# Rework of the conditioning gather and diagonal build, the router's logit and routing transposes with the start-up schedule, and the shared expert's last down projection

A Trainium2 kernel in raw Bass, reviewed for correctness before it was run.

## The reference

~~~python
import numpy as np
import jax
import jax.numpy as jnp
def _softmax(x, axis=-1):
    return jax.nn.softmax(x, axis=axis)
def _gelu(x):
    return jax.nn.gelu(x, approximate=True)
def _silu(x):
    return jax.nn.silu(x)
def _sigmoid(x):
    return jax.nn.sigmoid(x)
def _layernorm(x, axis=-1, eps=1e-05):
    m = jnp.mean(x, axis=axis, keepdims=True)
    v = jnp.var(x, axis=axis, keepdims=True)
    return (x - m) / jnp.sqrt(v + eps)
def _scatter_add(tgt, idx, src, axis=0):
    return tgt.at[idx].add(src)
def _segment_sum(src, seg, n):
    return jax.ops.segment_sum(src, seg, n)
kernel_name = 'mk_adaln_ffn_d1_seqx_r8_192d27'
def setup_inputs(seed: int=0):
    np.random.seed(seed)
    _w = jnp.asarray
    def _rec_inputs():
        import jax
        import jax.numpy as jnp
        _rk = jax.random.key(seed)
        x = -7.109e-05 + 0.9999 * jax.random.normal(jax.random.fold_in(_rk, 1), (32, 32, 256), jnp.float32)
        _lenS = 32 - jax.random.randint(jax.random.fold_in(_rk, 7), (32,), 0, max(1, 32 // 4) + 1, jnp.int32)
        _lenS2 = 32 - jax.random.randint(jax.random.fold_in(_rk, 8), (32,), 0, max(1, 32 // 4) + 1, jnp.int32)
        itok_B_1_198 = jax.random.randint(jax.random.fold_in(_rk, 11), (32,), 1, 199, jnp.int32)
        return (x, itok_B_1_198)
    x, itok_B_1_198 = _rec_inputs()
    def _L0_cond_setup():
        import jax, jax.numpy as jnp
        import numpy as np
        B, C, T = (128, 32, 256)
        S, D = (200, 32)
        key = jax.random.key(seed)
        k1, k2, k3 = jax.random.split(key, 3)
        x = jax.random.normal(k1, (B, C, T), dtype=jnp.float32)
        conditions = jax.random.randint(k2, (B,), 0, S, dtype=jnp.int64)
        weights = jax.random.normal(k3, (S, C, D), dtype=jnp.float32) / jnp.sqrt(jnp.float32(C))
        return {'x': x, 'conditions': conditions, 'weights': weights}
    _L0_cond_all = _L0_cond_setup()
    _L0_cond_in = {k: v for k, v in _L0_cond_all.items() if k in ('weights',)}
    del _L0_cond_all
    def _L0_ffn_setup():
        import jax, jax.numpy as jnp
        import numpy as np
        H = 256
        E = 64
        I = 64
        SI = 64
        TOP_K = 8
        B, T = (2, 64)
        key = jax.random.key(seed)
        ks = jax.random.split(key, 8)
        s = 0.02
        return {'h': jax.random.normal(ks[0], (B, T, H), jnp.float32), 'gate_w': jax.random.normal(ks[1], (E, H), jnp.float32) * s, 'gu_w': jax.random.normal(ks[2], (E, 2 * I, H), jnp.float32) * s, 'dp_w': jax.random.normal(ks[3], (E, H, I), jnp.float32) * s, 'sh_gate_w': jax.random.normal(ks[4], (SI, H), jnp.float32) * s, 'sh_up_w': jax.random.normal(ks[5], (SI, H), jnp.float32) * s, 'sh_down_w': jax.random.normal(ks[6], (H, SI), jnp.float32) * s, 'sh_gate1_w': jax.random.normal(ks[7], (1, H), jnp.float32) * s}
    _L0_ffn_all = _L0_ffn_setup()
    _L0_ffn_in = {k: v for k, v in _L0_ffn_all.items() if k in ('gate_w', 'gu_w', 'dp_w', 'sh_gate_w', 'sh_up_w', 'sh_down_w', 'sh_gate1_w')}
    del _L0_ffn_all
    return {'x': x, 'itok_B_1_198': itok_B_1_198, 'L0_cond_weights': _L0_cond_in['weights'], 'L0_ffn_gate_w': _L0_ffn_in['gate_w'], 'L0_ffn_gu_w': _L0_ffn_in['gu_w'], 'L0_ffn_dp_w': _L0_ffn_in['dp_w'], 'L0_ffn_sh_gate_w': _L0_ffn_in['sh_gate_w'], 'L0_ffn_sh_up_w': _L0_ffn_in['sh_up_w'], 'L0_ffn_sh_down_w': _L0_ffn_in['sh_down_w'], 'L0_ffn_sh_gate1_w': _L0_ffn_in['sh_gate1_w']}
def reference(x, itok_B_1_198, L0_cond_weights, L0_ffn_gate_w, L0_ffn_gu_w, L0_ffn_dp_w, L0_ffn_sh_gate_w, L0_ffn_sh_up_w, L0_ffn_sh_down_w, L0_ffn_sh_gate1_w):
    import jax
    import jax.numpy as jnp
    def _L0_cond_ref(x, conditions, weights):
        import jax, jax.numpy as jnp
        import numpy as np
        B, C, T = (128, 32, 256)
        S, D = (200, 32)
        w = weights[conditions]
        return jnp.einsum('bct,bcd->bdt', x, w)
    def _L0_ffn_ref(h, gate_w, gu_w, dp_w, sh_gate_w, sh_up_w, sh_down_w, sh_gate1_w):
        import jax, jax.numpy as jnp
        import numpy as np
        H = 256
        E = 64
        I = 64
        SI = 64
        TOP_K = 8
        B, T = (2, 64)
        Bb, Tt, Hh = h.shape
        x = h.reshape(Bb * Tt, Hh)
        N = x.shape[0]
        logits = x @ gate_w.T
        topv, topi = jax.lax.top_k(logits, TOP_K)
        rw = jax.nn.softmax(topv.astype(jnp.float32), axis=-1).astype(x.dtype)
        W = jnp.zeros((N, E), x.dtype).at[jnp.arange(N)[:, None], topi].set(rw)
        gu = jnp.einsum('nh,eih->nei', x, gu_w)
        gate, up = (gu[..., :I], gu[..., I:])
        inter = jax.nn.silu(gate) * up
        inter_w = inter * W[:, :, None]
        out = jnp.einsum('nei,ehi->nh', inter_w, dp_w)
        sh_inter = jax.nn.silu(x @ sh_gate_w.T) * (x @ sh_up_w.T)
        sh_out = sh_inter @ sh_down_w.T
        sh_g = jax.nn.sigmoid(x @ sh_gate1_w.T)
        out = out + sh_g * sh_out
        return out.reshape(Bb, Tt, Hh)
    x = x + _L0_ffn_ref(_L0_cond_ref(x, itok_B_1_198, L0_cond_weights), L0_ffn_gate_w, L0_ffn_gu_w, L0_ffn_dp_w, L0_ffn_sh_gate_w, L0_ffn_sh_up_w, L0_ffn_sh_down_w, L0_ffn_sh_gate1_w)
    return x
_drawn_inputs = setup_inputs
def setup_inputs(seed=0):
    import zlib
    import numpy as np
    out = dict(_drawn_inputs(seed))
    spreads = {}
    factors = {'L0_cond_weights': 8.0,
     'L0_ffn_gate_w': 8.0,
     'L0_ffn_gu_w': 8.0,
     'L0_ffn_dp_w': 8.0,
     'L0_ffn_sh_gate_w': 8.0,
     'L0_ffn_sh_up_w': 8.0,
     'L0_ffn_sh_down_w': 8.0,
     'L0_ffn_sh_gate1_w': 8.0}
    for name, (base, spread) in spreads.items():
        noise = np.random.default_rng([zlib.crc32(name.encode()), seed]).standard_normal(out[name].shape)
        drawn = base * np.exp(spread * noise) if base else spread * noise
        out[name] = jnp.asarray(drawn.astype(out[name].dtype))
    for name, factor in factors.items():
        out[name] = (out[name] * factor).astype(out[name].dtype)
    return out
~~~

## The kernel before

This version passed the check below.

~~~python
from contextlib import ExitStack
import concourse.bass as bass
from concourse import mybir
BATCH, CHAN, TIME = 32, 32, 256
STATES, COND = 200, 32
TOKENS = BATCH * COND
HALF = TOKENS // 2
KC = TIME // 128
EXPERTS, INNER, TOP = 64, 64, 8
PAIRS = EXPERTS // 2
LOGITS = EXPERTS + 2
BLOCKS = TOKENS // 128
GROUPS = BATCH * CHAN // 128
SLOTS = 4
WARM_UP = 24
UNITS = 2 * PAIRS
def adaln_moe_kernel(nc, x, x_t, itok, cond_w, router_w, gu_w, dp_w, out_t):
    f32, f32r, i32 = mybir.dt.float32, mybir.dt.float32r, mybir.dt.int32
    ALU = mybir.AluOpType
    ACT = mybir.ActivationFunctionType
    AX = mybir.AxisListType
    routing_dram = nc.dram_tensor("routing_dram", (EXPERTS + 1, TOKENS), f32, kind="Internal").ap()
    ctx = ExitStack()
    with ctx:
        def sb(name, shape, dt=f32):
            return ctx.enter_context(nc.sbuf_tensor(name, shape, dt))
        def ps(name, shape, dt=f32):
            return ctx.enter_context(nc.psum_tensor(name, shape, dt))
        def sem(name):
            return ctx.enter_context(nc.semaphore(name))
        x_sb = sb("x_sb", [128, GROUPS, TIME])
        itok_sb = sb("itok_sb", [128, GROUPS], i32)
        chan_of_row = sb("chan_of_row", [128, 1])
        clamped = sb("clamped", [128, GROUPS])
        table_row = sb("table_row", [128, GROUPS], i32)
        gathered = sb("gathered", [128, GROUPS, COND])
        diag = sb("diag", [128, GROUPS, 128])
        h_hi = sb("h_hi", [128, KC, TOKENS], f32r)
        h_lo = sb("h_lo", [128, KC, TOKENS], f32r)
        rw_raw = sb("rw_raw", [128, KC, LOGITS])
        rw_hi = sb("rw_hi", [128, KC, LOGITS], f32r)
        rw_lo = sb("rw_lo", [128, KC, LOGITS], f32r)
        top8 = sb("top8", [128, BLOCKS, TOP])
        shifted = sb("shifted", [128, BLOCKS, 2, EXPERTS])
        small = sb("small", [128, 2, 4 * TOP + 4])
        denom = sb("denom", [128, 2, 8])
        recip = sb("recip", [128, 2, 8])
        route = sb("route", [128, BLOCKS, EXPERTS + 1])
        route_t = sb("route_t", [EXPERTS + 1, TOKENS])
        ident = sb("ident", [128, 128])
        gu_raw = sb("gu_raw", [128, 2, KC * 256])
        gu_hi = sb("gu_hi", [128, 2, KC * 256], f32r)
        gu_lo = sb("gu_lo", [128, 2, KC * 256], f32r)
        dp_raw = sb("dp_raw", [128, 2, TIME])
        dp_hi = sb("dp_hi", [128, 2, TIME], f32r)
        dp_lo = sb("dp_lo", [128, 2, TIME], f32r)
        route_bc = sb("route_bc", [128, 2, TOKENS])
        silu_sb = sb("silu_sb", [128, 2, HALF])
        inter = sb("inter", [128, SLOTS, HALF])
        inter_hi = sb("inter_hi", [128, SLOTS, HALF], f32r)
        inter_lo = sb("inter_lo", [128, SLOTS, HALF], f32r)
        xt_sb = sb("xt_sb", [128, KC, TOKENS])
        out_sb = sb("out_sb", [128, KC, TOKENS])
        acc = ps("acc", [128, KC * 2, HALF])
        gate_ps = ps("gate_ps", [128, 2, HALF])
        up_ps = ps("up_ps", [128, 2, HALF])
        itok_in = sem("itok_in")
        x_in = sem("x_in")
        rw_in = sem("rw_in")
        xt_in = sem("xt_in")
        gu_in = [sem(f"gu_in{s}") for s in range(2)]
        dp_in = [sem(f"dp_in{s}") for s in range(2)]
        route_in = [sem(f"route_in{s}") for s in range(2)]
        route_first_in = [[sem(f"route_first_in{s}{h}") for h in range(2)] for s in range(2)]
        chan_ready = sem("chan_ready")
        clamp_done = sem("clamp_done")
        table_row_ready = sem("table_row_ready")
        gather_in = [sem(f"gather_in{g}") for g in range(GROUPS)]
        diag_zero = sem("diag_zero")
        diag_ready = sem("diag_ready")
        ident_step = sem("ident_step")
        h_ps_ready = sem("h_ps_ready")
        h_hi_ready = sem("h_hi_ready")
        h_ready = sem("h_ready")
        rw_hi_ready = sem("rw_hi_ready")
        rw_ready = sem("rw_ready")
        logits_ready = sem("logits_ready")
        router_step = sem("router_step")
        shifted_ready = sem("shifted_ready")
        exp_ready = sem("exp_ready")
        route_ready = sem("route_ready")
        route_t_ps_ready = sem("route_t_ps_ready")
        route_t_ready = sem("route_t_ready")
        route_out = sem("route_out")
        gu_hi_ready = sem("gu_hi_ready")
        gu_ready = sem("gu_ready")
        dp_hi_ready = sem("dp_hi_ready")
        dp_ready = sem("dp_ready")
        gate_done = sem("gate_done")
        up_done = sem("up_done")
        silu_done = sem("silu_done")
        gated = sem("gated")
        weighted = sem("weighted")
        inter_hi_ready = sem("inter_hi_ready")
        inter_ready = sem("inter_ready")
        down_done = sem("down_done")
        acc_done = sem("acc_done")
        out_ready = sem("out_ready")
        stored = sem("stored")
        block = ctx.enter_context(nc.Block())
        @block.sync
        def _(sp):
            for j in range(2):
                sp.dma_start(itok_sb[32 * j:32 * j + 32, :], itok[j:j + 1, :].to_broadcast([32, GROUPS])
                             ).then_inc(itok_in, 16)
            sp.dma_start(x_sb[:, :, :], x.rearrange("(g p) t -> p g t", p=128)).then_inc(x_in, 16)
            sp.dma_start(rw_raw[:, :, :], router_w.rearrange("(k p) e -> p k e", p=128)).then_inc(rw_in, 16)
            def load_gu(p, s):
                sp.dma_start(gu_raw[:, s, :], gu_w[bass.ds(p, 1), :, :].rearrange("a p n -> (a p) n")
                             ).then_inc(gu_in[s], 16)
            def load_dp(p, s):
                sp.dma_start(dp_raw[:, s, :], dp_w[bass.ds(p, 1), :, :].rearrange("a p n -> (a p) n")
                             ).then_inc(dp_in[s], 16)
            load_gu(0, 0)
            load_gu(1, 1)
            load_dp(0, 0)
            load_dp(1, 1)
            sp.wait_ge(gu_ready, 1)
            load_gu(2, 0)
            sp.wait_ge(gu_ready, 2)
            load_gu(3, 1)
            sp.wait_ge(dp_ready, 1)
            load_dp(2, 0)
            def load_route(p, s, n, arrived):
                for e in range(2):
                    sp.dma_start(route_bc[64 * e:64 * e + 64, s, n],
                                 routing_dram[bass.ds(p * 2 + e, 1), n].to_broadcast([64, n.stop - n.start])
                                 ).then_inc(arrived, 16)
            for half in range(2):
                n = slice(half * HALF, (half + 1) * HALF)
                sp.wait_ge(route_t_ready, half + 1)
                sp.dma_start(routing_dram[:, n], route_t[:, n]).then_inc(route_out, 16)
                sp.wait_ge(route_out, 16 * half + 16)
                for p in range(2):
                    load_route(p, p, n, route_first_in[p][half])
            sp.dma_start(xt_sb[:, :, :], x_t.rearrange("(k p) n -> p k n", p=128)).then_inc(xt_in, 16)
            def refill_route(i, s):
                sp.wait_ge(weighted, i * 4 + (2 * s + 2))
                load_route(i * 2 + (s + 2), s, slice(0, TOKENS), route_in[s])
            def refill_gu(i, s):
                sp.wait_ge(gu_ready, i * 2 + (s + 3))
                load_gu(i * 2 + (s + 4), s)
            def refill_dp(i, s):
                sp.wait_ge(dp_ready, i * 2 + (s + 2))
                load_dp(i * 2 + (s + 3), 1 - s)
            last = PAIRS // 2 - 2
            with sp.Fori(0, last) as i:
                for s in range(2):
                    refill_route(i, s)
                    refill_gu(i, s)
                    refill_dp(i, s)
            refill_route(last, 0)
            refill_gu(last, 0)
            refill_dp(last, 0)
            refill_route(last, 1)
            refill_dp(last, 1)
            sp.wait_ge(weighted, UNITS - 2)
            sp.dma_start(route_bc[0:64, 0, :], routing_dram[EXPERTS:EXPERTS + 1, :].to_broadcast([64, TOKENS])
                         ).then_inc(route_in[0], 16)
            for n, (half, k) in enumerate([(0, 0), (0, 1), (1, 0), (1, 1)]):
                sp.wait_ge(out_ready, n + 1)
                sp.dma_start(out_t[k * 128:k * 128 + 128, half * HALF:(half + 1) * HALF],
                             out_sb[:, k, half * HALF:(half + 1) * HALF]).then_inc(stored, 16)
            sp.wait_ge(stored, 64)
        @block.gpsimd
        def _(pool):
            for j in range(4):
                pool.iota(chan_of_row[32 * j:32 * j + 32, :], pattern=[[0, 1]], base=0, channel_multiplier=1,
                          allow_small_or_imprecise_dtypes=True).then_inc(chan_ready, 1)
            pool.wait_ge(chan_ready, 4)
            pool.memset(ident[:, :], 0.0).then_inc(ident_step, 1)
            pool.wait_ge(ident_step, 1)
            pool.affine_select(out=ident[:, :], in_=ident[:, :], compare_op=ALU.not_equal, fill=1.0,
                               base=0, pattern=[[-1, 128]], channel_multiplier=1).then_inc(ident_step, 1)
            pool.wait_ge(table_row_ready, 1)
            for g in range(GROUPS):
                pool.indirect_dma_start(
                    out=gathered[:, g, :], out_offset=None, in_=cond_w,
                    in_offset=bass.IndirectOffsetOnAxis(ap=table_row[:, g:g + 1], axis=0),
                    bounds_check=STATES * CHAN - 1, oob_is_err=False).then_inc(gather_in[g], 16)
            def weight(i, j, first):
                s, half = j // 2, j % 2
                pool.wait_ge(gated, i * 4 + (j + 1))
                if first:
                    pool.wait_ge(route_first_in[s][half], 32)
                elif half == 0:
                    pool.wait_ge(route_in[s], i * 32)
                pool.tensor_tensor(inter[:, j, :], inter[:, j, :],
                                   route_bc[:, s, half * HALF:(half + 1) * HALF], ALU.mult
                                   ).then_inc(weighted, 1)
            for j in range(SLOTS):
                weight(0, j, True)
            with pool.Fori(1, PAIRS // 2) as i:
                for j in range(SLOTS):
                    weight(i, j, False)
            pool.wait_ge(route_in[0], 16 * PAIRS - 16)
            for half in range(2):
                pool.wait_ge(gated, UNITS + half + 1)
                pool.tensor_tensor(inter[0:64, half, :], inter[0:64, half, :],
                                   route_bc[0:64, 0, half * HALF:(half + 1) * HALF], ALU.mult
                                   ).then_inc(weighted, 1)
        @block.scalar
        def _(act):
            for j in range(2, 4):
                act.dma_start(itok_sb[32 * j:32 * j + 32, :], itok[j:j + 1, :].to_broadcast([32, GROUPS])
                              ).then_inc(itok_in, 16)
            act.wait_ge(rw_in, 16)
            act.activation(rw_hi[:, :, :], rw_raw[:, :, :], ACT.Copy).then_inc(rw_hi_ready, 1)
            def split_gu(i, s, first):
                act.wait_ge(gu_in[s], i * 16 + 16)
                if not first:
                    act.wait_ge(up_done, i * 4 + (2 * s - 2))
                act.activation(gu_hi[:, s, :], gu_raw[:, s, :], ACT.Copy).then_inc(gu_hi_ready, 1)
            def split_dp(i, s, first):
                act.wait_ge(dp_in[s], i * 16 + 16)
                if not first:
                    act.wait_ge(down_done, i * 4 + (2 * s - 2))
                act.activation(dp_hi[:, s, :], dp_raw[:, s, :], ACT.Copy).then_inc(dp_hi_ready, 1)
            def silu(i, j, first):
                act.wait_ge(gate_done, i * 4 + (j + 1))
                if not (first and j < 2):
                    act.wait_ge(gated, i * 4 + (j - 1))
                act.activation(silu_sb[:, j % 2, :], gate_ps[:, j % 2, :], ACT.Silu).then_inc(silu_done, 1)
            def inter_split(i, j, first):
                act.wait_ge(weighted, i * 4 + (j + 1))
                if not first:
                    act.wait_ge(down_done, i * 4 + (j - 3))
                act.activation(inter_hi[:, j % SLOTS, :], inter[:, j % SLOTS, :], ACT.Copy
                               ).then_inc(inter_hi_ready, 1)
            def h_split(half):
                for k in range(KC):
                    act.wait_ge(h_ps_ready, half + 1)
                    act.activation(h_hi[:, k, half * HALF:(half + 1) * HALF], acc[:, 2 * k + half, :], ACT.Copy
                                   ).then_inc(h_hi_ready, 1)
            def router_exp(half):
                act.wait_ge(shifted_ready, half + 1)
                act.activation(small[:, half, :], small[:, half, :], ACT.Exp).then_inc(exp_ready, 1)
                act.activation(shifted[:, 4 * half:4 * half + 4, :, :], shifted[:, 4 * half:4 * half + 4, :, :],
                               ACT.Exp).then_inc(exp_ready, 1)
            split_gu(0, 0, True)
            split_gu(0, 1, True)
            split_dp(0, 0, True)
            split_dp(0, 1, True)
            h_split(0)
            h_split(1)
            router_exp(0)
            router_exp(1)
            for j in range(SLOTS):
                silu(0, j, True)
            split_gu(1, 0, False)
            for j in range(3):
                inter_split(0, j, True)
            with act.Fori(1, PAIRS // 2) as i:
                for j in range(SLOTS):
                    silu(i, j, False)
                    if j == 0:
                        inter_split(i - 1, 3, False)
                        split_gu(i, 1, False)
                    if j == 1:
                        inter_split(i, 0, False)
                        split_dp(i, 0, False)
                    if j == 2:
                        inter_split(i, 1, False)
                        split_gu(i + 1, 0, False)
                    if j == 3:
                        inter_split(i, 2, False)
                        split_dp(i, 1, False)
            last = PAIRS // 2
            inter_split(last - 1, 3, False)
            for half in range(2):
                act.wait_ge(gate_done, UNITS + half + 1)
                act.wait_ge(gated, UNITS + half - 1)
                act.activation(silu_sb[0:64, half, :], gate_ps[0:64, half, :], ACT.Silu).then_inc(silu_done, 1)
                if half == 0:
                    split_dp(last, 0, False)
            for half in range(2):
                act.wait_ge(weighted, UNITS + half + 1)
                act.wait_ge(down_done, UNITS + half - 3)
                act.activation(inter_hi[0:64, half, :], inter[0:64, half, :], ACT.Copy).then_inc(inter_hi_ready, 1)
        @block.vector
        def _(dve):
            dve.memset(diag[:, :, :], 0.0).then_inc(diag_zero, 1)
            dve.wait_ge(itok_in, 64)
            dve.tensor_scalar(clamped[:, :], itok_sb[:, :], 0.0, float(STATES - 1), ALU.max, ALU.min
                              ).then_inc(clamp_done, 1)
            dve.wait_ge(clamp_done, 1)
            dve.wait_ge(chan_ready, 4)
            dve.tensor_scalar(table_row[:, :], clamped[:, :], float(CHAN), chan_of_row[:, 0:1], ALU.mult, ALU.add
                              ).then_inc(table_row_ready, 1)
            dve.wait_ge(rw_hi_ready, 1)
            dve.tensor_tensor(rw_lo[:, :, :], rw_raw[:, :, :], rw_hi[:, :, :].bitcast(f32), ALU.subtract
                              ).then_inc(rw_ready, 1)
            dve.wait_ge(diag_zero, 1)
            def fill_diag(g):
                dve.wait_ge(gather_in[g], 16)
                for j in range(4):
                    r = slice(32 * j, 32 * j + 32)
                    dve.tensor_copy(diag[r, g, 32 * j:32 * j + 32], gathered[r, g, :]).then_inc(diag_ready, 1)
            def h_split(half):
                hs = slice(half * HALF, (half + 1) * HALF)
                for k in range(KC):
                    dve.wait_ge(h_hi_ready, 2 * half + k + 1)
                    dve.tensor_tensor(h_lo[:, k, hs], acc[:, 2 * k + half, :], h_hi[:, k, hs].bitcast(f32),
                                      ALU.subtract).then_inc(h_ready, 1)
            def split_gu(i, s):
                dve.wait_ge(gu_hi_ready, i * 2 + (s + 1))
                dve.tensor_tensor(gu_lo[:, s, :], gu_raw[:, s, :], gu_hi[:, s, :].bitcast(f32), ALU.subtract
                                  ).then_inc(gu_ready, 1)
            def split_dp(i, s):
                dve.wait_ge(dp_hi_ready, i * 2 + (s + 1))
                dve.tensor_tensor(dp_lo[:, s, :], dp_raw[:, s, :], dp_hi[:, s, :].bitcast(f32), ALU.subtract
                                  ).then_inc(dp_ready, 1)
            def gate(i, j, first):
                dve.wait_ge(silu_done, i * 4 + (j + 1))
                dve.wait_ge(up_done, i * 4 + (j + 1))
                if not first:
                    dve.wait_ge(inter_ready, i * 4 + (j - 3))
                dve.tensor_tensor(inter[:, j, :], silu_sb[:, j % 2, :], up_ps[:, j % 2, :], ALU.mult
                                  ).then_inc(gated, 1)
            def inter_split(i, j):
                dve.wait_ge(inter_hi_ready, i * 4 + (j + 1))
                dve.tensor_tensor(inter_lo[:, j, :], inter[:, j, :], inter_hi[:, j, :].bitcast(f32), ALU.subtract
                                  ).then_inc(inter_ready, 1)
            steps = [0]
            def step(ins):
                steps[0] += 1
                ins.then_inc(router_step, 1)
            def router_shift(half):
                b4 = slice(4 * half, 4 * half + 4)
                logits = acc[:, half, 0:4 * LOGITS].rearrange("p (b e) -> p b e", b=4)
                dve.wait_ge(logits_ready, half + 1)
                for b in range(4):
                    step(dve.max(top8[:, 4 * half + b, :], logits[:, b, 0:EXPERTS]))
                step(dve.tensor_scalar(small[:, half, 4 * TOP:4 * TOP + 4], logits[:, :, EXPERTS], -1.0, None,
                                       ALU.mult))
                dve.wait_ge(router_step, steps[0] - 1)
                for b in range(4):
                    step(dve.match_replace(shifted[:, 4 * half + b, 1, :], top8[:, 4 * half + b, :],
                                           logits[:, b, 0:EXPERTS], -3.0e38))
                step(dve.tensor_tensor(small[:, half, 0:4 * TOP].rearrange("p (b e) -> p b e", b=4),
                                       top8[:, b4, :], top8[:, b4, 0:1].to_broadcast([128, 4, TOP]), ALU.subtract))
                step(dve.tensor_tensor(shifted[:, b4, 0, :], logits[:, :, 0:EXPERTS],
                                       top8[:, b4, 0:1].to_broadcast([128, 4, EXPERTS]), ALU.subtract))
                dve.wait_ge(router_step, steps[0])
                dve.tensor_tensor(shifted[:, b4, 1, :], shifted[:, b4, 1, :],
                                  top8[:, b4, 0:1].to_broadcast([128, 4, EXPERTS]), ALU.subtract
                                  ).then_inc(shifted_ready, 1)
            def router_normalise(half):
                b4 = slice(4 * half, 4 * half + 4)
                dve.wait_ge(exp_ready, 2 * half + 1)
                step(dve.tensor_reduce(denom[:, half, 0:4],
                                       small[:, half, 0:4 * TOP].rearrange("p (b e) -> p b e", b=4), AX.X, ALU.add))
                step(dve.tensor_scalar(denom[:, half, 4:8], small[:, half, 4 * TOP:4 * TOP + 4], 1.0, None, ALU.add))
                dve.wait_ge(router_step, steps[0])
                step(dve.reciprocal(recip[:, half, :], denom[:, half, :]))
                dve.wait_ge(exp_ready, 2 * half + 2)
                step(dve.tensor_tensor(route[:, b4, 0:EXPERTS], shifted[:, b4, 0, :], shifted[:, b4, 1, :],
                                       ALU.subtract))
                dve.wait_ge(router_step, steps[0])
                dve.tensor_copy(route[:, b4, EXPERTS], recip[:, half, 4:8]).then_inc(route_ready, 1)
                dve.tensor_tensor(route[:, b4, 0:EXPERTS], route[:, b4, 0:EXPERTS],
                                  recip[:, half, 0:4].rearrange("p (b e) -> p b e", e=1)
                                  .to_broadcast([128, 4, EXPERTS]), ALU.mult).then_inc(route_ready, 1)
            def route_t_copy(half):
                dve.wait_ge(route_t_ps_ready, half + 1)
                dve.tensor_copy(route_t[:, half * HALF:(half + 1) * HALF], acc[0:EXPERTS + 1, 2 + half, :]
                                ).then_inc(route_t_ready, 1)
            split_gu(0, 0)
            for g in range(GROUPS // 2):
                fill_diag(g)
            split_gu(0, 1)
            for g in range(GROUPS // 2, GROUPS):
                fill_diag(g)
            h_split(0)
            h_split(1)
            split_dp(0, 0)
            split_dp(0, 1)
            router_shift(0)
            router_normalise(0)
            router_shift(1)
            route_t_copy(0)
            router_normalise(1)
            gate(0, 0, True)
            route_t_copy(1)
            gate(0, 1, True)
            gate(0, 2, True)
            gate(0, 3, True)
            split_gu(1, 0)
            for j in range(3):
                inter_split(0, j)
            with dve.Fori(1, PAIRS // 2) as i:
                for j in range(SLOTS):
                    gate(i, j, False)
                    if j == 0:
                        inter_split(i - 1, 3)
                        split_gu(i, 1)
                    if j == 1:
                        inter_split(i, 0)
                        split_dp(i, 0)
                    if j == 2:
                        inter_split(i, 1)
                        split_gu(i + 1, 0)
                    if j == 3:
                        inter_split(i, 2)
                        split_dp(i, 1)
            last = PAIRS // 2
            inter_split(last - 1, 3)
            for half in range(2):
                dve.wait_ge(silu_done, UNITS + half + 1)
                dve.wait_ge(inter_ready, UNITS + half - 3)
                dve.tensor_tensor(inter[0:64, half, :], silu_sb[0:64, half, :], gate_ps[64:128, half, :], ALU.mult
                                  ).then_inc(gated, 1)
                if half == 0:
                    split_dp(last, 0)
            for half in range(2):
                dve.wait_ge(inter_hi_ready, UNITS + half + 1)
                dve.tensor_tensor(inter_lo[0:64, half, :], inter[0:64, half, :],
                                  inter_hi[0:64, half, :].bitcast(f32), ALU.subtract).then_inc(inter_ready, 1)
            dve.wait_ge(xt_in, 16)
            for n, (half, k) in enumerate([(0, 0), (0, 1), (1, 0), (1, 1)]):
                hs = slice(half * HALF, (half + 1) * HALF)
                dve.wait_ge(acc_done, n + 1)
                dve.tensor_tensor(out_sb[:, k, hs], acc[:, 2 * k + half, :], xt_sb[:, k, hs], ALU.add
                                  ).then_inc(out_ready, 1)
        @block.tensor
        def _(pe):
            def passes(out, w_hi, w_lo, m_hi, m_lo, start, stop):
                pe.matmul(out, w_hi, m_hi, start=start, stop=False)
                pe.matmul(out, w_hi, m_lo, start=False, stop=False)
                return pe.matmul(out, w_lo, m_hi, start=False, stop=stop)
            def condition(half):
                for g in range(GROUPS // 2):
                    gg = half * (GROUPS // 2) + g
                    pe.wait_ge(diag_ready, 4 * gg + 4)
                    for k in range(KC):
                        mm = pe.matmul(acc[:, 2 * k + half, g * 128:g * 128 + 128],
                                       x_sb[:, gg, k * 128:k * 128 + 128], diag[:, gg, :], start=True, stop=True)
                mm.then_inc(h_ps_ready, 1)
            def logits(half):
                pe.wait_ge(h_ready, 2 * half + 2)
                for b in range(4):
                    n = slice((4 * half + b) * 128, (4 * half + b + 1) * 128)
                    for k in range(KC):
                        mm = passes(acc[:, half, b * LOGITS:(b + 1) * LOGITS], h_hi[:, k, n], h_lo[:, k, n],
                                    rw_hi[:, k, :], rw_lo[:, k, :], k == 0, k == KC - 1)
                mm.then_inc(logits_ready, 1)
            def route_transpose(half):
                pe.wait_ge(route_ready, 2 * half + 2)
                for b in range(4):
                    mm = pe.transpose(acc[0:EXPERTS + 1, 2 + half, b * 128:b * 128 + 128],
                                      route[:, 4 * half + b, :], ident[:, :])
                mm.then_inc(route_t_ps_ready, 1)
            def product(i, j, part, bank, done):
                s, half = j // 2, j % 2
                for k in range(KC):
                    w = slice(k * 256 + part * 128, k * 256 + part * 128 + 128)
                    n = slice(half * HALF, (half + 1) * HALF)
                    mm = passes(bank[:, half, :], gu_hi[:, s, w], gu_lo[:, s, w], h_hi[:, k, n], h_lo[:, k, n],
                                k == 0, k == KC - 1)
                mm.then_inc(done, 1)
            def gate_up(i, j, first):
                if j % 2 == 0:
                    pe.wait_ge(gu_ready, i * 2 + (j // 2 + 1))
                if not (first and j < 2):
                    pe.wait_ge(gated, i * 4 + (j - 1))
                product(i, j, 0, gate_ps, gate_done)
                product(i, j, 1, up_ps, up_done)
            def down(i, j, first):
                s, half = j // 2, j % 2
                if half == 0:
                    pe.wait_ge(dp_ready, i * 2 + (s + 1))
                pe.wait_ge(inter_ready, i * 4 + (j + 1))
                for k in range(KC):
                    w = slice(k * 128, k * 128 + 128)
                    mm = passes(acc[:, 2 * k + half, :], dp_hi[:, s, w], dp_lo[:, s, w],
                                inter_hi[:, j, :], inter_lo[:, j, :], first and s == 0, False)
                mm.then_inc(down_done, 1)
            pe.wait_ge(ident_step, 2)
            with pe.Fori(0, WARM_UP) as _:
                pe.matmul(gate_ps[:, 0, 0:128], ident[:, :], ident[:, :], start=True, stop=True)
            pe.wait_ge(x_in, 16)
            condition(0)
            condition(1)
            pe.wait_ge(rw_ready, 1)
            logits(0)
            logits(1)
            gate_up(0, 0, True)
            route_transpose(0)
            gate_up(0, 1, True)
            route_transpose(1)
            gate_up(0, 2, True)
            gate_up(0, 3, True)
            for j in range(SLOTS):
                gate_up(1, j, False)
                down(0, j, True)
            with pe.Fori(2, PAIRS // 2) as i:
                for j in range(SLOTS):
                    gate_up(i, j, False)
                    down(i - 1, j, False)
            last = PAIRS // 2
            pe.wait_ge(gu_ready, PAIRS + 1)
            for half in range(2):
                pe.wait_ge(gated, UNITS + half - 1)
                for k in range(KC):
                    w = slice(k * 256, k * 256 + 128)
                    n = slice(half * HALF, (half + 1) * HALF)
                    mm = passes(gate_ps[:, half, :], gu_hi[:, 0, w], gu_lo[:, 0, w], h_hi[:, k, n], h_lo[:, k, n],
                                k == 0, k == KC - 1)
                mm.then_inc(gate_done, 1)
                down(last - 1, half, False)
            for j in range(2, SLOTS):
                down(last - 1, j, False)
            pe.wait_ge(dp_ready, PAIRS + 1)
            for half in range(2):
                pe.wait_ge(inter_ready, UNITS + half + 1)
                for k in range(KC):
                    w = slice(k * 128, k * 128 + 128)
                    passes(acc[:, 2 * k + half, :], dp_hi[0:64, 0, w], dp_lo[0:64, 0, w],
                           inter_hi[0:64, half, :], inter_lo[0:64, half, :], False, True).then_inc(acc_done, 1)
def kernel(x, itok_B_1_198, L0_cond_weights, L0_ffn_gate_w, L0_ffn_gu_w, L0_ffn_dp_w, L0_ffn_sh_gate_w,
           L0_ffn_sh_up_w, L0_ffn_sh_down_w, L0_ffn_sh_gate1_w):
    import numpy as np
    import concourse.bacc as bacc
    from concourse.bass_utils import run_bass_kernel_spmd
    x, gu, dp = np.asarray(x), np.asarray(L0_ffn_gu_w), np.asarray(L0_ffn_dp_w)
    sh_gate, sh_up, sh_down = map(np.asarray, (L0_ffn_sh_gate_w, L0_ffn_sh_up_w, L0_ffn_sh_down_w))
    f32 = gu.dtype
    gu_all = np.zeros((PAIRS + 1, 128, KC, 2, 128), f32)
    gu_all[:PAIRS] = gu.reshape(PAIRS, 2, 2, INNER, KC, 128).transpose(0, 5, 4, 2, 1, 3).reshape(
        PAIRS, 128, KC, 2, 128)
    gu_all[PAIRS, :, :, 0, :INNER] = sh_gate.reshape(INNER, KC, 128).transpose(2, 1, 0)
    gu_all[PAIRS, :, :, 0, INNER:] = sh_up.reshape(INNER, KC, 128).transpose(2, 1, 0)
    dp_all = np.zeros((PAIRS + 1, 128, TIME), f32)
    dp_all[:PAIRS] = dp.reshape(PAIRS, 2, TIME, INNER).transpose(0, 1, 3, 2).reshape(PAIRS, 128, TIME)
    dp_all[PAIRS, :INNER] = sh_down.T
    router = np.zeros((TIME, LOGITS), f32)
    router[:, :EXPERTS] = np.asarray(L0_ffn_gate_w).T
    router[:, EXPERTS] = np.asarray(L0_ffn_sh_gate1_w)[0]
    arrays = {
        "x": np.ascontiguousarray(x.reshape(BATCH * CHAN, TIME)),
        "x_t": np.ascontiguousarray(x.reshape(TOKENS, TIME).T),
        "itok": np.ascontiguousarray(np.asarray(itok_B_1_198).reshape(GROUPS, 4).T),
        "cond_w": np.ascontiguousarray(np.asarray(L0_cond_weights).reshape(STATES * CHAN, COND)),
        "router_w": router,
        "gu_w": gu_all.reshape(PAIRS + 1, 128, KC * 256),
        "dp_w": dp_all,
    }
    nc = bacc.Bacc("TRN2", target_bir_lowering=False, num_devices=1)
    args = [nc.dram_tensor(f"in_{n}", a.shape, mybir.dt.from_np(a.dtype), kind="ExternalInput").ap()
            for n, a in arrays.items()]
    out = nc.dram_tensor("out_t", (TIME, TOKENS), mybir.dt.from_np(x.dtype), kind="ExternalOutput").ap()
    adaln_moe_kernel(nc, *args, out)
    r = run_bass_kernel_spmd(nc, [{f"in_{n}": a for n, a in arrays.items()}], core_ids=[0])
    return np.ascontiguousarray(r.results[0]["out_t"].T).reshape(x.shape)
~~~

## The change

The gather now fetches one 4 KiB weight matrix per batch in a single indirect DMA. A 32×32 block transpose on the Vector engine and eight strided copies then place the matrices on the block diagonals. Router logits are computed with the router weights stationary and 512 tokens moving, copied to SBUF and transposed back on the Tensor engine, and the first expert's work fills the router's waits. The shared expert's high and low parts are stacked on 128 partitions against a duplicated down matrix, so its three matmul passes become two.

~~~diff
--- before.py
+++ after.py
@@ -28,13 +28,12 @@
             return ctx.enter_context(nc.psum_tensor(name, shape, dt))
         def sem(name):
             return ctx.enter_context(nc.semaphore(name))
         x_sb = sb("x_sb", [128, GROUPS, TIME])
-        itok_sb = sb("itok_sb", [128, GROUPS], i32)
-        chan_of_row = sb("chan_of_row", [128, 1])
-        clamped = sb("clamped", [128, GROUPS])
-        table_row = sb("table_row", [128, GROUPS], i32)
-        gathered = sb("gathered", [128, GROUPS, COND])
+        itok_sb = sb("itok_sb", [BATCH, 1], i32)
+        table_row = sb("table_row", [BATCH, 1], i32)
+        gathered = sb("gathered", [BATCH, CHAN * COND])
+        turned = sb("turned", [CHAN, COND, BATCH])
         diag = sb("diag", [128, GROUPS, 128])
         h_hi = sb("h_hi", [128, KC, TOKENS], f32r)
         h_lo = sb("h_lo", [128, KC, TOKENS], f32r)
         rw_raw = sb("rw_raw", [128, KC, LOGITS])
@@ -45,8 +44,9 @@
         small = sb("small", [128, 2, 4 * TOP + 4])
         denom = sb("denom", [128, 2, 8])
         recip = sb("recip", [128, 2, 8])
         route = sb("route", [128, BLOCKS, EXPERTS + 1])
+        logit_t = sb("logit_t", [LOGITS, TOKENS])
         route_t = sb("route_t", [EXPERTS + 1, TOKENS])
         ident = sb("ident", [128, 128])
         gu_raw = sb("gu_raw", [128, 2, KC * 256])
         gu_hi = sb("gu_hi", [128, 2, KC * 256], f32r)
@@ -58,8 +58,9 @@
         silu_sb = sb("silu_sb", [128, 2, HALF])
         inter = sb("inter", [128, SLOTS, HALF])
         inter_hi = sb("inter_hi", [128, SLOTS, HALF], f32r)
         inter_lo = sb("inter_lo", [128, SLOTS, HALF], f32r)
+        shared_inter = sb("shared_inter", [128, 2, HALF], f32r)
         xt_sb = sb("xt_sb", [128, KC, TOKENS])
         out_sb = sb("out_sb", [128, KC, TOKENS])
         acc = ps("acc", [128, KC * 2, HALF])
         gate_ps = ps("gate_ps", [128, 2, HALF])
@@ -71,20 +72,21 @@
         gu_in = [sem(f"gu_in{s}") for s in range(2)]
         dp_in = [sem(f"dp_in{s}") for s in range(2)]
         route_in = [sem(f"route_in{s}") for s in range(2)]
         route_first_in = [[sem(f"route_first_in{s}{h}") for h in range(2)] for s in range(2)]
-        chan_ready = sem("chan_ready")
-        clamp_done = sem("clamp_done")
         table_row_ready = sem("table_row_ready")
-        gather_in = [sem(f"gather_in{g}") for g in range(GROUPS)]
+        gather_in = sem("gather_in")
+        turned_ready = sem("turned_ready")
         diag_zero = sem("diag_zero")
         diag_ready = sem("diag_ready")
         ident_step = sem("ident_step")
         h_ps_ready = sem("h_ps_ready")
         h_hi_ready = sem("h_hi_ready")
         h_ready = sem("h_ready")
         rw_hi_ready = sem("rw_hi_ready")
         rw_ready = sem("rw_ready")
+        logit_t_ps_ready = sem("logit_t_ps_ready")
+        logit_t_ready = sem("logit_t_ready")
         logits_ready = sem("logits_ready")
         router_step = sem("router_step")
         shifted_ready = sem("shifted_ready")
         exp_ready = sem("exp_ready")
@@ -109,11 +111,9 @@
         stored = sem("stored")
         block = ctx.enter_context(nc.Block())
         @block.sync
         def _(sp):
-            for j in range(2):
-                sp.dma_start(itok_sb[32 * j:32 * j + 32, :], itok[j:j + 1, :].to_broadcast([32, GROUPS])
-                             ).then_inc(itok_in, 16)
+            sp.dma_start(itok_sb[:, :], itok).then_inc(itok_in, 16)
             sp.dma_start(x_sb[:, :, :], x.rearrange("(g p) t -> p g t", p=128)).then_inc(x_in, 16)
             sp.dma_start(rw_raw[:, :, :], router_w.rearrange("(k p) e -> p k e", p=128)).then_inc(rw_in, 16)
             def load_gu(p, s):
                 sp.dma_start(gu_raw[:, s, :], gu_w[bass.ds(p, 1), :, :].rearrange("a p n -> (a p) n")
@@ -173,22 +173,17 @@
                              out_sb[:, k, half * HALF:(half + 1) * HALF]).then_inc(stored, 16)
             sp.wait_ge(stored, 64)
         @block.gpsimd
         def _(pool):
-            for j in range(4):
-                pool.iota(chan_of_row[32 * j:32 * j + 32, :], pattern=[[0, 1]], base=0, channel_multiplier=1,
-                          allow_small_or_imprecise_dtypes=True).then_inc(chan_ready, 1)
-            pool.wait_ge(chan_ready, 4)
             pool.memset(ident[:, :], 0.0).then_inc(ident_step, 1)
             pool.wait_ge(ident_step, 1)
             pool.affine_select(out=ident[:, :], in_=ident[:, :], compare_op=ALU.not_equal, fill=1.0,
                                base=0, pattern=[[-1, 128]], channel_multiplier=1).then_inc(ident_step, 1)
             pool.wait_ge(table_row_ready, 1)
-            for g in range(GROUPS):
-                pool.indirect_dma_start(
-                    out=gathered[:, g, :], out_offset=None, in_=cond_w,
-                    in_offset=bass.IndirectOffsetOnAxis(ap=table_row[:, g:g + 1], axis=0),
-                    bounds_check=STATES * CHAN - 1, oob_is_err=False).then_inc(gather_in[g], 16)
+            pool.indirect_dma_start(
+                out=gathered[:, :], out_offset=None, in_=cond_w,
+                in_offset=bass.IndirectOffsetOnAxis(ap=table_row[:, 0:1], axis=0),
+                bounds_check=STATES - 1, oob_is_err=False).then_inc(gather_in, 16)
             def weight(i, j, first):
                 s, half = j // 2, j % 2
                 pool.wait_ge(gated, i * 4 + (j + 1))
                 if first:
@@ -210,11 +205,8 @@
                                    route_bc[0:64, 0, half * HALF:(half + 1) * HALF], ALU.mult
                                    ).then_inc(weighted, 1)
         @block.scalar
         def _(act):
-            for j in range(2, 4):
-                act.dma_start(itok_sb[32 * j:32 * j + 32, :], itok[j:j + 1, :].to_broadcast([32, GROUPS])
-                              ).then_inc(itok_in, 16)
             act.wait_ge(rw_in, 16)
             act.activation(rw_hi[:, :, :], rw_raw[:, :, :], ACT.Copy).then_inc(rw_hi_ready, 1)
             def split_gu(i, s, first):
                 act.wait_ge(gu_in[s], i * 16 + 16)
@@ -238,11 +230,19 @@
                 act.activation(inter_hi[:, j % SLOTS, :], inter[:, j % SLOTS, :], ACT.Copy
                                ).then_inc(inter_hi_ready, 1)
             def h_split(half):
                 for k in range(KC):
-                    act.wait_ge(h_ps_ready, half + 1)
+                    act.wait_ge(h_ps_ready, 2 * half + k + 1)
                     act.activation(h_hi[:, k, half * HALF:(half + 1) * HALF], acc[:, 2 * k + half, :], ACT.Copy
                                    ).then_inc(h_hi_ready, 1)
+            def logit_t_copy(half):
+                act.wait_ge(logit_t_ps_ready, half + 1)
+                act.activation(logit_t[:, half * HALF:(half + 1) * HALF], acc[0:LOGITS, half, :], ACT.Copy
+                               ).then_inc(logit_t_ready, 1)
+            def route_t_copy(half):
+                act.wait_ge(route_t_ps_ready, half + 1)
+                act.activation(route_t[:, half * HALF:(half + 1) * HALF], acc[0:EXPERTS + 1, half, :], ACT.Copy
+                               ).then_inc(route_t_ready, 1)
             def router_exp(half):
                 act.wait_ge(shifted_ready, half + 1)
                 act.activation(small[:, half, :], small[:, half, :], ACT.Exp).then_inc(exp_ready, 1)
                 act.activation(shifted[:, 4 * half:4 * half + 4, :, :], shifted[:, 4 * half:4 * half + 4, :, :],
@@ -252,13 +252,19 @@
             split_dp(0, 0, True)
             split_dp(0, 1, True)
             h_split(0)
             h_split(1)
+            logit_t_copy(0)
+            logit_t_copy(1)
+            silu(0, 0, True)
             router_exp(0)
+            silu(0, 1, True)
+            route_t_copy(0)
             router_exp(1)
-            for j in range(SLOTS):
-                silu(0, j, True)
+            silu(0, 2, True)
+            route_t_copy(1)
             split_gu(1, 0, False)
+            silu(0, 3, True)
             for j in range(3):
                 inter_split(0, j, True)
             with act.Fori(1, PAIRS // 2) as i:
                 for j in range(SLOTS):
@@ -280,33 +286,33 @@
             for half in range(2):
                 act.wait_ge(gate_done, UNITS + half + 1)
                 act.wait_ge(gated, UNITS + half - 1)
                 act.activation(silu_sb[0:64, half, :], gate_ps[0:64, half, :], ACT.Silu).then_inc(silu_done, 1)
-                if half == 0:
-                    split_dp(last, 0, False)
+            split_dp(last, 0, False)
             for half in range(2):
                 act.wait_ge(weighted, UNITS + half + 1)
-                act.wait_ge(down_done, UNITS + half - 3)
-                act.activation(inter_hi[0:64, half, :], inter[0:64, half, :], ACT.Copy).then_inc(inter_hi_ready, 1)
+                act.activation(shared_inter[0:64, half, :], inter[0:64, half, :], ACT.Copy
+                               ).then_inc(inter_hi_ready, 1)
         @block.vector
         def _(dve):
             dve.memset(diag[:, :, :], 0.0).then_inc(diag_zero, 1)
-            dve.wait_ge(itok_in, 64)
-            dve.tensor_scalar(clamped[:, :], itok_sb[:, :], 0.0, float(STATES - 1), ALU.max, ALU.min
-                              ).then_inc(clamp_done, 1)
-            dve.wait_ge(clamp_done, 1)
-            dve.wait_ge(chan_ready, 4)
-            dve.tensor_scalar(table_row[:, :], clamped[:, :], float(CHAN), chan_of_row[:, 0:1], ALU.mult, ALU.add
+            dve.wait_ge(itok_in, 16)
+            dve.tensor_scalar(table_row[:, :], itok_sb[:, :], 0.0, float(STATES - 1), ALU.max, ALU.min
                               ).then_inc(table_row_ready, 1)
+            dve.wait_ge(gather_in, 16)
+            dve.transpose(turned[:, :, :], gathered[:, :].rearrange("b (c d) -> b d c", d=COND)
+                          ).then_inc(turned_ready, 1)
+            dve.wait_ge(diag_zero, 1)
+            dve.wait_ge(turned_ready, 1)
+            by_place = turned[:, :, :].rearrange("c d (g j) -> c j g d", j=4)
+            for half in range(2):
+                g = slice(4 * half, 4 * half + 4)
+                for j in range(4):
+                    dve.tensor_copy(diag[32 * j:32 * j + 32, g, 32 * j:32 * j + 32], by_place[:, j, g, :]
+                                    ).then_inc(diag_ready, 1)
             dve.wait_ge(rw_hi_ready, 1)
             dve.tensor_tensor(rw_lo[:, :, :], rw_raw[:, :, :], rw_hi[:, :, :].bitcast(f32), ALU.subtract
                               ).then_inc(rw_ready, 1)
-            dve.wait_ge(diag_zero, 1)
-            def fill_diag(g):
-                dve.wait_ge(gather_in[g], 16)
-                for j in range(4):
-                    r = slice(32 * j, 32 * j + 32)
-                    dve.tensor_copy(diag[r, g, 32 * j:32 * j + 32], gathered[r, g, :]).then_inc(diag_ready, 1)
             def h_split(half):
                 hs = slice(half * HALF, (half + 1) * HALF)
                 for k in range(KC):
                     dve.wait_ge(h_hi_ready, 2 * half + k + 1)
@@ -336,9 +342,9 @@
                 steps[0] += 1
                 ins.then_inc(router_step, 1)
             def router_shift(half):
                 b4 = slice(4 * half, 4 * half + 4)
-                logits = acc[:, half, 0:4 * LOGITS].rearrange("p (b e) -> p b e", b=4)
+                logits = acc[:, 2 + half, 0:4 * LOGITS].rearrange("p (b e) -> p b e", b=4)
                 dve.wait_ge(logits_ready, half + 1)
                 for b in range(4):
                     step(dve.max(top8[:, 4 * half + b, :], logits[:, b, 0:EXPERTS]))
                 step(dve.tensor_scalar(small[:, half, 4 * TOP:4 * TOP + 4], logits[:, :, EXPERTS], -1.0, None,
@@ -370,33 +376,23 @@
                 dve.tensor_copy(route[:, b4, EXPERTS], recip[:, half, 4:8]).then_inc(route_ready, 1)
                 dve.tensor_tensor(route[:, b4, 0:EXPERTS], route[:, b4, 0:EXPERTS],
                                   recip[:, half, 0:4].rearrange("p (b e) -> p b e", e=1)
                                   .to_broadcast([128, 4, EXPERTS]), ALU.mult).then_inc(route_ready, 1)
-            def route_t_copy(half):
-                dve.wait_ge(route_t_ps_ready, half + 1)
-                dve.tensor_copy(route_t[:, half * HALF:(half + 1) * HALF], acc[0:EXPERTS + 1, 2 + half, :]
-                                ).then_inc(route_t_ready, 1)
             split_gu(0, 0)
-            for g in range(GROUPS // 2):
-                fill_diag(g)
-            split_gu(0, 1)
-            for g in range(GROUPS // 2, GROUPS):
-                fill_diag(g)
             h_split(0)
             h_split(1)
+            split_gu(0, 1)
             split_dp(0, 0)
             split_dp(0, 1)
             router_shift(0)
+            gate(0, 0, True)
             router_normalise(0)
             router_shift(1)
-            route_t_copy(0)
+            gate(0, 1, True)
             router_normalise(1)
-            gate(0, 0, True)
-            route_t_copy(1)
-            gate(0, 1, True)
             gate(0, 2, True)
+            split_gu(1, 0)
             gate(0, 3, True)
-            split_gu(1, 0)
             for j in range(3):
                 inter_split(0, j)
             with dve.Fori(1, PAIRS // 2) as i:
                 for j in range(SLOTS):
@@ -419,14 +415,13 @@
                 dve.wait_ge(silu_done, UNITS + half + 1)
                 dve.wait_ge(inter_ready, UNITS + half - 3)
                 dve.tensor_tensor(inter[0:64, half, :], silu_sb[0:64, half, :], gate_ps[64:128, half, :], ALU.mult
                                   ).then_inc(gated, 1)
-                if half == 0:
-                    split_dp(last, 0)
+            split_dp(last, 0)
             for half in range(2):
                 dve.wait_ge(inter_hi_ready, UNITS + half + 1)
-                dve.tensor_tensor(inter_lo[0:64, half, :], inter[0:64, half, :],
-                                  inter_hi[0:64, half, :].bitcast(f32), ALU.subtract).then_inc(inter_ready, 1)
+                dve.tensor_tensor(shared_inter[64:128, half, :], inter[0:64, half, :],
+                                  shared_inter[0:64, half, :].bitcast(f32), ALU.subtract).then_inc(inter_ready, 1)
             dve.wait_ge(xt_in, 16)
             for n, (half, k) in enumerate([(0, 0), (0, 1), (1, 0), (1, 1)]):
                 hs = slice(half * HALF, (half + 1) * HALF)
                 dve.wait_ge(acc_done, n + 1)
@@ -438,27 +433,33 @@
                 pe.matmul(out, w_hi, m_hi, start=start, stop=False)
                 pe.matmul(out, w_hi, m_lo, start=False, stop=False)
                 return pe.matmul(out, w_lo, m_hi, start=False, stop=stop)
             def condition(half):
-                for g in range(GROUPS // 2):
-                    gg = half * (GROUPS // 2) + g
-                    pe.wait_ge(diag_ready, 4 * gg + 4)
-                    for k in range(KC):
+                pe.wait_ge(diag_ready, 4 * half + 4)
+                for k in range(KC):
+                    for g in range(GROUPS // 2):
+                        gg = half * (GROUPS // 2) + g
                         mm = pe.matmul(acc[:, 2 * k + half, g * 128:g * 128 + 128],
                                        x_sb[:, gg, k * 128:k * 128 + 128], diag[:, gg, :], start=True, stop=True)
-                mm.then_inc(h_ps_ready, 1)
+                    mm.then_inc(h_ps_ready, 1)
             def logits(half):
                 pe.wait_ge(h_ready, 2 * half + 2)
+                for k in range(KC):
+                    n = slice(half * HALF, (half + 1) * HALF)
+                    mm = passes(acc[0:LOGITS, half, :], rw_hi[:, k, :], rw_lo[:, k, :], h_hi[:, k, n], h_lo[:, k, n],
+                                k == 0, k == KC - 1)
+                mm.then_inc(logit_t_ps_ready, 1)
+            def logits_transpose(half):
+                pe.wait_ge(logit_t_ready, half + 1)
                 for b in range(4):
                     n = slice((4 * half + b) * 128, (4 * half + b + 1) * 128)
-                    for k in range(KC):
-                        mm = passes(acc[:, half, b * LOGITS:(b + 1) * LOGITS], h_hi[:, k, n], h_lo[:, k, n],
-                                    rw_hi[:, k, :], rw_lo[:, k, :], k == 0, k == KC - 1)
+                    mm = pe.transpose(acc[:, 2 + half, b * LOGITS:(b + 1) * LOGITS], logit_t[:, n],
+                                      ident[0:LOGITS, 0:LOGITS])
                 mm.then_inc(logits_ready, 1)
             def route_transpose(half):
                 pe.wait_ge(route_ready, 2 * half + 2)
                 for b in range(4):
-                    mm = pe.transpose(acc[0:EXPERTS + 1, 2 + half, b * 128:b * 128 + 128],
+                    mm = pe.transpose(acc[0:EXPERTS + 1, half, b * 128:b * 128 + 128],
                                       route[:, 4 * half + b, :], ident[:, :])
                 mm.then_inc(route_t_ps_ready, 1)
             def product(i, j, part, bank, done):
                 s, half = j // 2, j % 2
@@ -485,21 +486,26 @@
                     mm = passes(acc[:, 2 * k + half, :], dp_hi[:, s, w], dp_lo[:, s, w],
                                 inter_hi[:, j, :], inter_lo[:, j, :], first and s == 0, False)
                 mm.then_inc(down_done, 1)
             pe.wait_ge(ident_step, 2)
-            with pe.Fori(0, WARM_UP) as _:
-                pe.matmul(gate_ps[:, 0, 0:128], ident[:, :], ident[:, :], start=True, stop=True)
+            with pe.Fori(0, WARM_UP // 4) as _:
+                for _ in range(4):
+                    pe.matmul(gate_ps[:, 0, 0:128], ident[:, :], ident[:, :], start=True, stop=True)
             pe.wait_ge(x_in, 16)
             condition(0)
             condition(1)
             pe.wait_ge(rw_ready, 1)
             logits(0)
             logits(1)
-            gate_up(0, 0, True)
+            logits_transpose(0)
+            pe.wait_ge(gu_ready, 1)
+            product(0, 0, 0, gate_ps, gate_done)
+            logits_transpose(1)
+            product(0, 0, 1, up_ps, up_done)
+            gate_up(0, 1, True)
             route_transpose(0)
-            gate_up(0, 1, True)
+            gate_up(0, 2, True)
             route_transpose(1)
-            gate_up(0, 2, True)
             gate_up(0, 3, True)
             for j in range(SLOTS):
                 gate_up(1, j, False)
                 down(0, j, True)
@@ -523,11 +529,12 @@
             pe.wait_ge(dp_ready, PAIRS + 1)
             for half in range(2):
                 pe.wait_ge(inter_ready, UNITS + half + 1)
                 for k in range(KC):
-                    w = slice(k * 128, k * 128 + 128)
-                    passes(acc[:, 2 * k + half, :], dp_hi[0:64, 0, w], dp_lo[0:64, 0, w],
-                           inter_hi[0:64, half, :], inter_lo[0:64, half, :], False, True).then_inc(acc_done, 1)
+                    w, out = slice(k * 128, k * 128 + 128), acc[:, 2 * k + half, :]
+                    pe.matmul(out, dp_hi[:, 0, w], shared_inter[:, half, :], start=False, stop=False)
+                    pe.matmul(out, dp_lo[0:64, 0, w], shared_inter[0:64, half, :], start=False, stop=True
+                              ).then_inc(acc_done, 1)
 def kernel(x, itok_B_1_198, L0_cond_weights, L0_ffn_gate_w, L0_ffn_gu_w, L0_ffn_dp_w, L0_ffn_sh_gate_w,
            L0_ffn_sh_up_w, L0_ffn_sh_down_w, L0_ffn_sh_gate1_w):
     import numpy as np
     import concourse.bacc as bacc
@@ -541,17 +548,17 @@
     gu_all[PAIRS, :, :, 0, :INNER] = sh_gate.reshape(INNER, KC, 128).transpose(2, 1, 0)
     gu_all[PAIRS, :, :, 0, INNER:] = sh_up.reshape(INNER, KC, 128).transpose(2, 1, 0)
     dp_all = np.zeros((PAIRS + 1, 128, TIME), f32)
     dp_all[:PAIRS] = dp.reshape(PAIRS, 2, TIME, INNER).transpose(0, 1, 3, 2).reshape(PAIRS, 128, TIME)
-    dp_all[PAIRS, :INNER] = sh_down.T
+    dp_all[PAIRS] = np.concatenate([sh_down.T, sh_down.T])
     router = np.zeros((TIME, LOGITS), f32)
     router[:, :EXPERTS] = np.asarray(L0_ffn_gate_w).T
     router[:, EXPERTS] = np.asarray(L0_ffn_sh_gate1_w)[0]
     arrays = {
         "x": np.ascontiguousarray(x.reshape(BATCH * CHAN, TIME)),
         "x_t": np.ascontiguousarray(x.reshape(TOKENS, TIME).T),
-        "itok": np.ascontiguousarray(np.asarray(itok_B_1_198).reshape(GROUPS, 4).T),
-        "cond_w": np.ascontiguousarray(np.asarray(L0_cond_weights).reshape(STATES * CHAN, COND)),
+        "itok": np.ascontiguousarray(itok_B_1_198).reshape(BATCH, 1),
+        "cond_w": np.ascontiguousarray(np.asarray(L0_cond_weights).reshape(STATES, CHAN * COND)),
         "router_w": router,
         "gu_w": gu_all.reshape(PAIRS + 1, 128, KC * 256),
         "dp_w": dp_all,
     }
~~~

## The check

The check is the build for the chip, then a run in the instruction-level simulator with its race detector on. The run must end, and the outputs must be finite and agree with the reference within bounds. The ways it can end:

A. it passes
B. a data race: two accesses to the same memory (SBUF, PSUM or DRAM) that nothing orders, a PSUM bank conflict among them
C. a semaphore race: a wait that different increments can meet, or an increment or clear that is not ordered with a wait and can change what the wait sees
D. deadlock or hang: instructions wait on each other for ever, whether the build finds the cycle, the simulator stops, or the run times out
E. NaN or inf turns up in an output or on the way
F. wrong values: finite, but they differ from the reference by more than the check allows
G. a read of memory that was never written or still holds another tile's data, or an access out of bounds
H. the build refuses the kernel: no space, an operand or instruction that the hardware rules do not allow, or a check of the builder such as low-precision accumulation
I. the chip stops the program with an error

## The review, before the run

**Conditioning layout.** `gathered[b, c*32+d]` is viewed as `b d c`. Each 32-element run of the stream is therefore one `[b, c]` block, and `turned[c, d, b]` results. `by_place[c, j, g, d]` is `turned[c, d, 4g+j]`. Row 128g+32j+c of `x` is batch 4g+j, channel c, so `diag[32j+c, g, 32j+d]` gets the right weight. The chain is `itok_in` 16, `table_row_ready` 1, `gather_in` 16, `turned_ready` 1, with `diag_zero` before the copies. The table is 200×1024 and the bound is `STATES - 1`. `diag_ready` reaches 4 and then 8, against waits of `4 * half + 4`. Output starts 0/32/64/96 with 32 partitions are legal.

**PSUM `acc` banks.**
- `condition` fills bank 2k+half and now increments `h_ps_ready` per k. Waits 1 to 4 in `2 * half + k + 1` match this order.
- `logits(half)` writes bank half after `h_ready` 2half+2, when ACT and DVE have finished with it.
- `logits_transpose(half)` writes bank 2+half, freed by the same wait. DVE reads it at `acc[:, 2 + half, ...]`, and 4×66 = 264 floats fit one bank.
- `route_transpose(half)` reuses bank half. PE has already waited for `logit_t_ready` 2, so ACT's copies are over.
- `down(0, half)` overwrites banks half and 2+half. `inter_ready` depends on `weighted`, then `route_first_in[0][half]`, then `route_t_ready`, which follows both the ACT copy and DVE's logit reads.
- Concurrent engines sit on different banks at each step.

**Start-up order, for deadlock.**
- ACT runs silu(0,0), exp(0), silu(0,1), route copy 0, exp(1), silu(0,2), route copy 1, split_gu(1,0), silu(0,3).
- PE runs transpose 0, gate, transpose 1, up, pair (0,1), route 0, (0,2), route 1, (0,3).
- DVE runs shift 0, gate 0, normalise 0, shift 1, gate 1, normalise 1, gate 2, split_gu(1,0), gate 3.
- Each wait looks backwards. `route_ready` 4 needs exp(1), which needs only route copy 0 and shift 1. `gu_hi_ready` 3 needs route copy 1, `up_done` 2 and `gu_in[0]` 32, and SP issues that load after `gu_ready` 1.
- silu(0,2) and silu(0,3) still wait for `gated` 1 and 2 before reusing `silu_sb`.

**Router numerics.** The three products are the same as before with operands exchanged. Row 65 of `logit_t` is computed from zero weights, so nothing is unwritten. The fp32 transpose uses `ident[0:LOGITS, 0:LOGITS]`, whose size matches K = 66. Top-8 and `match_replace` read the same PSUM copy, so they agree with each other.

**Shared tail.** `shared_inter` is new, so dropping the `down_done` wait is sound. ACT writes rows 0:64 and increments `inter_hi_ready` to 65 and 66. DVE writes rows 64:128 from two SBUF inputs that both start at partition 0, taking `inter_ready` to 65 and 66. With `sh_down.T` stacked twice, K=128 gives hi·hi + hi·lo, and the second matmul adds lo·hi on 64 rows. `split_dp(16, 0)` waits for `dp_in[0]` 272, which is 17 loads, and `down_done` 62, the last use of slot 0. `dp_ready` totals 2+30+1 = 33. Moving this split after both silus adds no cycle, because PE reaches `gate_done` 66 without it. `acc_done` rises four times in the order DVE reads.

**Steady loops.** Bodies and counts are unchanged; `gu_ready` still totals 33.

**Space and dtypes.** About 130 KiB per partition, against roughly 208 usable. PSUM is 4+2+2 banks. All f32r matmul operands come from f32r writes. The Trainium skill's PSUM page reports float32r among measured matmuls with partial output columns and rounds the cleared region up to whole quadrants, so M=66 starting at partition 0 is unremarkable.

**Least trusted place.** `dve.transpose` with a strided 3-D fp32 input. The Trainium skill's VectorE page gives 32×32 blocks into SBUF, and both free sizes here are multiples of 32. Only an unstated limit of the builder on dtype or pattern could refuse it.

A 87%, B 2%, C 1%, D 2%, E 1%, F 3%, G 1%, H 3%, I 0%.
Forecast: A.

## The result

The version passed the check.

## Which parts matter

Each of these was run through the same check:

- the change without its part at lines 214 to 289 (from `for j in range(2, 4):`) of the kernel before: was refused by the build ("IndexError: slice (Some(64), Some(96), None) for dimension 0 is out of range [0, 32] for [32, 1] /   line 559, in kernel: adaln_moe_kernel(nc, *args, out) /   line 207, in adaln_moe_kernel: @block.scalar")

## Why

The whole version passed. The only other run keeps the old scalar-engine code from `for j in range(2, 4):` onward, and the build refuses it. On the first trip of that Python loop, `j` is 2, so the slice is 64 to 96, and `itok_sb` now has shape [32, 1]. This shows that the old index loads cannot stay with the new shape. The build stopped there, so the run says nothing about that part's waits or order. What follows rests on the code and the pass, and every slip named is not run.

**Placement.** `rearrange("b (c d) -> b d c", d=COND)` makes each 32-element run a batch-by-channel block, so the transpose gives `turned[c, d, b]`. The view `"c d (g j) -> c j g d"` with `j=4` reads batch 4g+j. That is the batch at rows 32j to 32j+31 of group g in `x_sb`. Swapping g and j would keep every shape and pair weights with the wrong batches.

**Condition banks.** `condition` now increments `h_ps_ready` once per k, four times in all, and the wait became `2 * half + k + 1`. ACT can read bank `half` while PE fills bank 2+half. With the old `half + 1`, half 0's second increment would satisfy half 1's waits, and ACT could read a bank still being written.

**Router banks.**
- Transposed logits use bank `half`, token-major logits bank 2+half, and transposed routes bank `half` again.
- `pe.wait_ge(h_ready, 2 * half + 2)` frees the first two.
- `pe.wait_ge(logit_t_ready, half + 1)` in `logits_transpose` shows that ACT has read bank `half` before `route_transpose` overwrites it.
- `down(0, half, True)` waits on `inter_ready`, which lies behind `weighted`, `route_first_in` and `route_t_ready`.

**Start-up order.** The second half's normalisation is the tight spot.
- On DVE, `gate(0, 1, True)` comes before `router_normalise(1)` and needs `silu_done` 2 and `up_done` 2.
- PE runs `gate_up(0, 1, True)` before both route transposes.
- ACT runs `silu(0, 1, True)` before `route_t_copy(1)`.
- Had that silu and `silu(0, 2, True)` both stood after `route_t_copy(1)`, the copy would wait for `route_transpose(1)`, that for `route_ready` 4, that for `gate(0, 1, True)`, and that for the silus queued behind the copy: a cycle.

**Shared tail.** `shared_inter` holds the high part on rows 0:64 and the low part on 64:128. `np.concatenate([sh_down.T, sh_down.T])` makes the 128-row matmul give hi·hi plus hi·lo, and the 64-row matmul adds lo·hi. These are the same three products as before. Zeros in the second half of `dp_all[PAIRS]` would drop hi·lo; whether the bounds would notice is not settled.

The dropped `down_done` wait is covered by the new buffer. ACT also reaches these copies only after `split_dp(last, 0, False)` has waited for `down_done` 62, so in-flight readers of slots 0 and 1 are finished in any case. DVE's subtraction waits for `inter_hi_ready` 65 and 66, and PE's matmuls for `inter_ready` 65 and 66 and `dp_ready` 33.

The evidence does not show how large the numerical margin is, or which of these waits is the only one holding its hazard off.

## On a chip

The pass leaves open whether the chip handles the strided three-dimensional fp32 input of `dve.transpose` as simulated, and nothing shown settles that. For the tail's `dve.tensor_tensor(shared_inter[64:128, half, :], ...)`, both SBUF inputs start at partition 0, so the hang that the Trainium skill's VectorE page describes for inputs in different quadrants does not start from it; this rests on that page and the code.

## The review in hindsight

The forecast was right. The deciding step was the start-up listing of the three engines' orders with "Each wait looks backwards", backed by concrete values for `route_ready`, `gu_hi_ready` and `gated`. The bank-by-bank account of `acc` and the tail counts of 65, 66, 62 and 33 also hold.

One line is bare assertion: "Concurrent engines sit on different banks at each step". It is true, but it needed pairs. While PE runs `logits_transpose(0)` on bank 2, ACT may copy from bank 1; while DVE reads bank 2 in `router_shift(0)`, PE may write bank 3; while ACT copies routes from bank 0, PE may write `gate_ps` and `up_ps` in `gate_up(0, 2, True)`. PE's write of bank 1 in `route_transpose(1)` comes after that copy, because `route_ready` 4 needs `router_exp(1)`, which follows `route_t_copy(0)` on ACT.

The doubt over `dve.transpose` was fairly kept as the least trusted place, since no line of the kernel settles what the builder accepts. The pass settles it for the build and the simulator. The tail note could have added that ACT's earlier wait for `down_done` 62 already covers the removed waits.

## What to carry to other kernels

When a tensor's shape shrinks, look for every engine that loads part of it: here the other queue's old slices were refused by the build. When one increment per half becomes one per bank, recount every wait on that semaphore, because an old threshold can be met by the wrong half. When work is interleaved into start-up waits, write each engine's order side by side and follow every wait to an earlier instruction. When a wait is dropped, name the new buffer or the earlier wait that replaces it.
